# A change to a kernel

A Trainium2 kernel in Tile. Each change is traced through the code before it is run; then its result is given, and at the end why.

## The inputs

From the reference program:

~~~python
kernel_name = 'mk_gnn_preln_d2_gnn_r8_870605'
_drawn_inputs = setup_inputs
def setup_inputs(seed: int=0):
    np.random.seed(seed)
    _w = jnp.asarray
    def _rec_inputs():
        import jax
        import jax.numpy as jnp
        _gk = jax.random.key(seed)
        x = -0.0003019 + 1 * jax.random.normal(jax.random.fold_in(_gk, 1), (2500, 1024), jnp.float32)
        src = jax.random.randint(jax.random.fold_in(_gk, 2), (80000,), 0, 2500, jnp.int32)
        dst = jnp.minimum((2500 * jax.random.uniform(jax.random.fold_in(_gk, 3), (80000,)) ** 2.0).astype(jnp.int32), 19999)
        _o = jnp.argsort(dst, stable=True)
        src = src[_o]
        dst = dst[_o]
        edge_weight = jax.random.uniform(jax.random.fold_in(_gk, 13), (80000,), jnp.float32, 0.0, 0.999998)
        return (x, src, dst, edge_weight)
    x, src, dst, edge_weight = _rec_inputs()
    def _L0_gnn_setup():
        import jax, jax.numpy as jnp
        import numpy as np
        N_NODES = 2500
        N_EDGES = 40000
        F_IN = 1024
        F_OUT = 1024
        key = jax.random.key(seed)
        k1, k2, k3, k4, k5 = jax.random.split(key, 5)
        x = jax.random.normal(k1, (N_NODES, F_IN), dtype=jnp.float32)
        std = 1.0 / np.sqrt(F_OUT)
        W = jax.random.uniform(k2, (F_IN, F_OUT), minval=-std, maxval=std, dtype=jnp.float32)
        edge_w = jax.random.uniform(k3, (N_EDGES,), dtype=jnp.float32)
        src = jax.random.randint(k4, (N_EDGES,), 0, N_NODES, dtype=jnp.int32)
        dst = jax.random.randint(k5, (N_EDGES,), 0, N_NODES, dtype=jnp.int32)
        return {'x': x, 'W': W, 'edge_w': edge_w, 'src': src, 'dst': dst}
    _L0_gnn_all = _L0_gnn_setup()
    _L0_gnn_in = {k: v for k, v in _L0_gnn_all.items() if k in ('W',)}
    del _L0_gnn_all
    def _L1_gnn_setup():
        import jax, jax.numpy as jnp
        import numpy as np
        N = 2500
        E = 40000
        D_IN = 1024
        D_OUT = 1024
        key = jax.random.key(seed)
        k1, k2, k3, k4 = jax.random.split(key, 4)
        x = jax.random.normal(k1, (N, D_IN), dtype=jnp.float32)
        edge_index = jax.random.randint(k2, (2, E), 0, N, dtype=jnp.int64)
        W = jax.random.normal(k3, (D_OUT, D_IN), dtype=jnp.float32) * (1.0 / np.sqrt(D_IN))
        b = jax.random.normal(k4, (D_OUT,), dtype=jnp.float32) * 0.01
        return {'x': x, 'edge_index': edge_index, 'W': W, 'b': b}
    _L1_gnn_all = _L1_gnn_setup()
    _L1_gnn_in = {k: v for k, v in _L1_gnn_all.items() if k in ('W', 'b')}
    del _L1_gnn_all
    return {'x': x, 'src': src, 'dst': dst, 'edge_weight': edge_weight, 'L0_gnn_W': _L0_gnn_in['W'], 'L1_gnn_W': _L1_gnn_in['W'], 'L1_gnn_b': _L1_gnn_in['b']}
def setup_inputs(seed=0):
    import zlib
    import numpy as np
    out = dict(_drawn_inputs(seed))
    spreads = {}
    factors = {'L1_gnn_b': 37.236}
    for name, (base, spread) in spreads.items():
        noise = np.random.default_rng([zlib.crc32(name.encode()), seed]).standard_normal(out[name].shape)
        drawn = base * np.exp(spread * noise) if base else spread * noise
        out[name] = jnp.asarray(drawn.astype(out[name].dtype))
    for name, factor in factors.items():
        out[name] = (out[name] * factor).astype(out[name].dtype)
    return out
~~~

## The kernel

This version passes the check below. Parts that the changes do not touch are left out, as marked.

~~~python
from contextlib import ExitStack
import concourse.bass as bass
import concourse.tile as tile
from concourse import mybir
from concourse.bass import ds
from concourse.masks import make_identity
from concourse._compat import with_exitstack
F32 = mybir.dt.float32
F32R = mybir.dt.float32r
BF = mybir.dt.bfloat16
F16 = mybir.dt.float16
I32 = mybir.dt.int32
U8 = mybir.dt.uint8
AF = mybir.ActivationFunctionType
ALU = mybir.AluOpType
DVE = mybir.EngineType.DVE
P = 128
EPS = 1e-5
NOWHERE = 999.0
TILE_BLOCKS = (146, 62, 48, 41, 36, 33, 30, 28, 27, 25, 24, 23, 22, 21, 21, 20, 20, 19, 19, 10)
WINDOWS = ((4, 10), (3, 11), (2, 10), (2, 11), (2, 12), (2, 13), (2, 14), (2, 15), (2, 16), (2, 17), (2, 18), (2, 18),
           (2, 19), (2, 20), (2, 20), (2, 21), (2, 22), (2, 22), (2, 23), (2, 23))
DENSE = 4
LEAD = 4.0
BEHIND = 5
OPENING = 8
TAIL = 68
ORDER = (3, 4, 5, 6, 2, 7, 8, 9, 1, 10, 11, 12, 13, 0, 14, 15, 16, 17, 18, 19)
@with_exitstack
def direct(
    ctx: ExitStack,
    tc: tile.TileContext,
    xT: bass.AP,
    x: bass.AP,
    src: bass.AP,
    dst: bass.AP,
    edge_weight: bass.AP,
    w0: bass.AP,
    w1t: bass.AP,
    b1: bass.AP,
    out: bass.AP,
    edges: bass.AP,
    missing: bass.AP,
):
    nc = tc.nc
    N, D = x.shape
    E = src.shape[0]
    NT = -(-N // P)
    KC = D // P
    H = D // 2
    NB = E // P
    BC = 5
    BP = NB // BC
    assert NB * P == E and BP * BC == NB and len(TILE_BLOCKS) == NT
    K0 = [sum(TILE_BLOCKS[:t]) for t in range(NT + 1)]
    NBP = K0[NT]
    QC = -(-NBP // P)
    KD = K0[DENSE]
    def rows(t):
        return min(P, N - t * P)
    keep = ctx.enter_context(tc.tile_pool(name="keep", bufs=1))
    dram = ctx.enter_context(tc.tile_pool(name="dram", bufs=1, space=bass.MemoryType.DRAM))
    support = dram.tile([N, D], F32, name="support")
    cnat = dram.tile([NT, NT, P, P], F16, name="cnat")
    x1_d = [dram.tile([P, D], F32, name=f"x1_d{t}") for t in range(NT)]
    hid_d = [dram.tile([P, D], F32, name=f"hid_d{t}") for t in range(NT)]
    ident = keep.tile([P, P], F32, name="ident")
    make_identity(nc, ident)
    ident16 = keep.tile([P, P], F16, name="ident16")
    nc.vector.tensor_copy(ident16, ident)
    iota = keep.tile([P, P], F32, name="iota")
    nc.gpsimd.iota(iota, pattern=[[1, P]], base=0, channel_multiplier=0,
                   allow_small_or_imprecise_dtypes=True)
    ones = keep.tile([P, P], F32, name="ones")
    nc.vector.memset(ones, 1.0)
    eps = keep.tile([P, 1], F32, name="eps")
    nc.vector.memset(eps, EPS)
    dis = keep.tile([P, NT], F32, name="dis")
    deg = keep.tile([P, NT], F32, name="deg")
    zero = keep.tile([P, 1], F32, name="zero")
    nc.vector.memset(zero, 0.0)
    placed = keep.tile([P, 3], F32, name="placed")
    first = ctx.enter_context(ExitStack())
    lay = first.enter_context(tc.tile_pool(name="lay", bufs=1))
    work = first.enter_context(tc.tile_pool(name="work", bufs=2))
    psum = first.enter_context(tc.tile_pool(name="psum", bufs=2, space=bass.MemoryType.PSUM))
    ohs = first.enter_context(tc.tile_pool(name="ohs", bufs=8))
    cpool = first.enter_context(tc.tile_pool(name="cpool", bufs=3))
    wpool = first.enter_context(tc.tile_pool(name="wpool", bufs=1, reuse_waits="tile"))
    sup_ctx = tc.tile_pool(name="sup", bufs=4, side="right")
    sup = sup_ctx.__enter__()
    prep_ctx = tc.tile_pool(name="prep", bufs=1)
    prep = prep_ctx.__enter__()
    def moments(xt, pool):
        stats = pool.tile([P, 2, 6], F32, name="stats")
        for h in range(2):
            nc.vector.bn_stats(stats[:, h, :], xt[:, h * H:(h + 1) * H])
        mv = pool.tile([P, 2], F32, name="mv")
        nc.vector.bn_aggr(mv, stats)
        return mv
    def normed(xt, pool):
        mv = moments(xt, pool)
        rstd = pool.tile([P, 2], F32, name="rstd")
        nc.scalar.activation(rstd[:, 0:1], mv[:, 1:2], AF.Sqrt, bias=eps)
        nc.vector.reciprocal(rstd[:, 0:1], rstd[:, 0:1])
        nc.vector.scalar_tensor_tensor(rstd[:, 1:2], mv[:, 0:1], -1.0, rstd[:, 0:1], op0=ALU.mult, op1=ALU.mult)
        hn = pool.tile([P, D], F32, name="hn")
        nc.scalar.activation(hn, xt, AF.Relu, scale=rstd[:, 0:1], bias=rstd[:, 1:2])
        return hn
    def load_rows(t, pool):
        xt = pool.tile([P, D], F32, name="xt")
        if rows(t) < P:
            nc.vector.memset(xt, 0.0)
        nc.sync.dma_start(xt[:rows(t), :], x[t * P:t * P + rows(t), :])
        return xt
    def load_tile(t):
        xt = load_rows(t, sup)
        hT = sup.tile([P, KC, P], F32, name="hT", bufs=AHEAD + 1)
        if rows(t) < P:
            nc.gpsimd.memset(hT, 0.0)
        nc.sync.dma_start(hT[:, :, :rows(t)], xT[:, t * P:t * P + rows(t)].rearrange("(k p) n -> p k n", p=P))
        return xt, hT
    def transposed_rows(xt, hT):
        mv = moments(xt, sup)
        rstd = sup.tile([P, 1], F32, name="rstd")
        nc.scalar.activation(rstd, mv[:, 1:2], AF.Sqrt, bias=eps)
        nc.vector.reciprocal(rstd, rstd)
        diag = sup.tile([P, P], F32, name="diag", bufs=2)
        nc.vector.tensor_scalar(diag, ident, mv[:, 0:1], None, op0=ALU.mult)
        ps = psum.tile([P, 4, P], F32, name="pT")
        nc.tensor.matmul(ps[:, 0, :], ones, diag, start=True, stop=True)
        nc.vector.tensor_tensor(hT, hT, ps[:, 0:1, :].to_broadcast([P, KC, P]), op=ALU.subtract)
        nc.scalar.activation(hT, hT, AF.Relu)
        return hT, rstd
    AHEAD = 4
    heads = prep.tile([BP, BC, 1], I32, name="heads")
    nc.sync.dma_start(heads, dst.rearrange("(p c e) -> p c e", p=BP, e=P)[:, :, 0:1])
    w0_sb = [wpool.tile([P, D], F32, name=f"w{k}") for k in range(KC)]
    loaded = {}
    for t in range(AHEAD):
        loaded[t] = load_tile(t)
        for k in range(KC) if t < 2 else ():
            nc.sync.dma_start(w0_sb[k][:, t * H:(t + 1) * H], w0[k * P:(k + 1) * P, t * H:(t + 1) * H])
    ready = {t: transposed_rows(*loaded.pop(t)) for t in range(2)}
    tops = prep.tile([P, NT], F32, name="tops")
    nc.gpsimd.iota(tops, pattern=[[P, NT]], base=0, channel_multiplier=0, allow_small_or_imprecise_dtypes=True)
    top = prep.tile([NT, 1], F32, name="top")
    nc.gpsimd.iota(top, pattern=[[0, 1]], base=0, channel_multiplier=P, allow_small_or_imprecise_dtypes=True)
    kio = prep.tile([P, QC], F32, name="kio")
    nc.gpsimd.iota(kio, pattern=[[P, QC]], base=0, channel_multiplier=1, allow_small_or_imprecise_dtypes=True)
    from_tile = prep.tile([P, QC, NT], F32, name="from_tile")
    last = prep.tile([P, 2, NT], F32, name="last")
# ... lines 153 to 156 left out
    tile_row = prep.tile([P, QC], F32, name="tile_row")
    nc.vector.tensor_reduce(tile_row, from_tile, axis=mybir.AxisListType.X, op=ALU.add)
    nc.vector.tensor_scalar(tile_row, tile_row, -1.0, float(P), op0=ALU.add, op1=ALU.mult)
    heads_f = prep.tile([BP, BC], F32, name="heads_f")
    nc.vector.tensor_copy(heads_f, heads.rearrange("p c o -> p (c o)"))
    below = prep.tile([BP, NT, BC], F32, name="below")
    nc.vector.tensor_tensor(below, heads_f[:, None, :].to_broadcast([BP, NT, BC]),
                            tops[:BP, :, None].to_broadcast([BP, NT, BC]), op=ALU.is_lt)
    cnt = prep.tile([BP, NT], F32, name="cnt")
    nc.vector.tensor_reduce(cnt, below, axis=mybir.AxisListType.X, op=ALU.add)
    ps = psum.tile([P, 4, P], F32, name="pT")
    nc.tensor.matmul(ps[:NT, 0, :2], cnt, ones[:BP, :2], start=True, stop=True)
    block = prep.tile([NT, 1], F32, name="block")
    nc.vector.tensor_scalar(block, ps[:NT, 0, 0:1], -1.0, 0.0, op0=ALU.add, op1=ALU.max)
    block_i = prep.tile([NT, 1], I32, name="block_i")
    nc.vector.tensor_copy(block_i, block)
    there = prep.tile([NT, P], I32, name="there")
# ... lines 174 to 176 left out
    there_f = prep.tile([NT, P], F32, name="there_f")
    nc.vector.tensor_copy(there_f, there)
    start = prep.tile([NT, 1], F32, name="start")
    nc.vector.tensor_scalar(there_f, there_f, top, None, op0=ALU.is_lt, op1=ALU.add, accum_out=start)
    nc.vector.scalar_tensor_tensor(start, block, float(P), start, op0=ALU.mult, op1=ALU.add)
    spread = prep.tile([NT, NT], F32, name="spread")
    nc.vector.tensor_scalar(spread, ident[:NT, :NT], start, None, op0=ALU.mult)
    ps = psum.tile([P, 4, P], F32, name="pT")
    nc.tensor.matmul(ps[:, 0, :NT], ones[:NT, :], spread, start=True, stop=True)
    delta = prep.tile([P, NT], F32, name="delta")
    nc.vector.tensor_tensor(delta, ps[:, 0, :NT], last[:, 0], op=ALU.min)
    nc.vector.tensor_sub(delta, delta, last[:, 1])
    step = prep.tile([P, NT], F32, name="step")
# ... lines 190 to 192 left out
    edge_f = prep.tile([P, QC], F32, name="edge_f")
    nc.vector.tensor_reduce(edge_f, from_tile, axis=mybir.AxisListType.X, op=ALU.add)
    nc.vector.scalar_tensor_tensor(edge_f, kio, float(P), edge_f, op0=ALU.mult, op1=ALU.add)
    edge_i = prep.tile([P, QC], I32, name="edge_i")
    nc.vector.tensor_scalar(edge_i, edge_f, 3.0, None, op0=ALU.mult)
    total = lay.tile([P, NT, P], F16, name="total")
    nc.gpsimd.memset(total, 0.0)
    bias = lay.tile([P, D], F32, name="bias")
    src_p = lay.tile([P, QC, P], I32, name="src_p")
    row_p = lay.tile([P, QC, P], F32, name="row_p")
    wgt_p = lay.tile([P, QC, P], F32, name="wgt_p")
    got = prep.tile([P, QC, P, 3], I32, name="got")
    table = edges.rearrange("(k e) c -> k (e c)", e=P)
    for c in range(QC):
        n = min(P, NBP - c * P)
        nc.gpsimd.indirect_dma_start(
            out=got[:n, c].rearrange("p e q -> p (e q)"), out_offset=None, in_=table,
            in_offset=bass.IndirectOffsetOnAxis(ap=edge_i[:n, c:c + 1], axis=1))
    for t in range(2, AHEAD):
        ready[t] = transposed_rows(*loaded.pop(t))
    last_pe = None
    last_count = None
    fences = []
    def on_pe(i):
        nonlocal last_pe
        last_pe = i
        if len(fences) >= BEHIND and fences[-BEHIND] is not None:
            order_behind(i, fences[-BEHIND])
        return i
    def order_behind(i, other):
        tc.add_manual_dep(i.ins, other.ins.name,
                          mybir.DependencyInfo(mybir.DependencyClass.NoSync, mybir.DependencyReason.SCHED_ONLY),
                          reason="order of the steps")
    def product(vT, ws, mm):
        for h in range(2):
            for k in range(KC):
                on_pe(nc.tensor.matmul(mm[:, h, :], vT[:, k, :], ws[k][:, h * H:(h + 1) * H],
                                       start=(k == 0), stop=(k == KC - 1)))
                if k % 2:
                    yield
    def products(t):
        hT, rstd = ready.pop(t)
        mm = psum.tile([P, 2, H], F32, name="mm")
        yield from product(hT, w0_sb, mm)
        row = sup.tile([P, D], F32, name="row", bufs=2)
        nc.scalar.activation(row, mm.rearrange("p h d -> p (h d)"), AF.Copy, scale=rstd)
        nc.sync.dma_start(support[t * P:t * P + rows(t), :], row[:rows(t), :])
    for t in range(2):
        for _ in products(t):
            pass
    got_f = prep.tile([P, 2, QC, P], F32, name="got_f")
    for i, to in enumerate((row_p, src_p, wgt_p)):
        for c0 in range(0, QC, 4):
            ps = psum.tile([P, 4, P], F32, name="pT")
            m = min(4, QC - c0)
            for c in range(c0, c0 + m):
                n = min(P, NBP - c * P)
                if i == 2:
                    v = got[:n, c, :, 2].bitcast(F32)
                else:
                    v = got_f[:n, i, c, :]
                    if i == 0:
                        nc.vector.tensor_scalar(v, got[:n, c, :, i], tile_row[:n, c:c + 1], None, op0=ALU.subtract)
                    else:
                        nc.vector.tensor_copy(v, got[:n, c, :, i])
                nc.tensor.transpose(ps[:, c - c0, :n], v, ident[:n, :n])
# ... lines 259 to 266 left out
    head = prep.tile([P, P], F32, name="head")
    nc.vector.memset(head, 0.0)
    nc.vector.memset(head[0:1, :], 1.0)
    second = prep.tile([P, NBP - K0[2]], F32, name="second")
# ... lines 271 to 275 left out
    roof = prep.tile([P, NBP], F32, name="roof")
    for t in range(NT):
        nc.gpsimd.memset(roof[:, K0[t]:K0[t + 1]], float(P - WINDOWS[t][1]))
    first_row = prep.tile([P, NBP], F32, name="first_row")
    for a in range(0, NBP, 4 * P):
        n = min(4 * P, NBP - a)
        ps = psum.tile([P, 4, P], F32, name="pT")
        ps = ps.rearrange("p a b -> p (a b)")
        nc.tensor.matmul(ps[:, :n], head, row_p[:, a:a + n], start=True, stop=True)
        nc.vector.scalar_tensor_tensor(first_row[:, a:a + n], ps[:, :n], 0.0, roof[:, a:a + n],
                                       op0=ALU.max, op1=ALU.min)
    groups = {}
    NG = 0
    for t in range(NT):
        g = WINDOWS[t][0]
        groups[t] = [(NG + i, k, min(k + g, K0[t + 1])) for i, k in enumerate(range(K0[t], K0[t + 1], g))]
        NG += len(groups[t]) + -len(groups[t]) % 4
    base = prep.tile([P, NBP], F32, name="base")
    nc.vector.tensor_copy(base, first_row)
    base_i = lay.tile([1, NG], I32, name="base_i")
    nc.vector.memset(base_i, 0)
    for t in range(NT):
# ... lines 298 to 300 left out
        for a, n, m, g0 in ((a, n, g, g0), (a + n * g, int((b - a) % g > 0), (b - a) % g, g0 + n)):
            if n:
                v = first_row[:, a:a + n * m].rearrange("p (n g) -> p n g", g=m)
                nc.vector.tensor_copy(base_i[0:1, g0:g0 + n], v[0:1, :, 0])
                for q in range(1, m) if t < 2 else ():
                    nc.vector.tensor_copy(base[:, a:a + n * m].rearrange("p (n g) -> p n g", g=m)[:, :, q], v[:, :, 0])
    a = K0[2]
# ... lines 308 to 310 left out
    inside = prep.tile([P, NBP], F32, name="inside")
# ... lines 312 to 314 left out
    part = prep.tile([P, NBP], I32, name="part")
    hi_t = prep.tile([P, NBP], F32, name="hi_t")
    low = lay.tile([P, NBP], F32, name="low")
    nc.vector.tensor_scalar(part, src_p[:, :NBP], 7, None, op0=ALU.arith_shift_right)
    nc.vector.tensor_copy(hi_t, part)
    nc.vector.tensor_scalar(part, src_p[:, :NBP], P - 1, None, op0=ALU.bitwise_and)
    nc.vector.tensor_copy(low, part)
    key = lay.tile([P, NBP], F32, name="key")
    wide = prep.tile([P, NBP], F32, name="wide")
    for t in range(NT):
        nc.gpsimd.memset(wide[:, K0[t]:K0[t + 1]], float(WINDOWS[t][1]))
    off = prep.tile([P, NBP], F32, name="off")
# ... lines 327 to 334 left out
    wpart = lay.tile([P, 3, KD], F32, name="wpart")
    wb = prep.tile([P, KD], BF, name="wb")
    rest = wgt_p[:, :KD]
    for i in range(2):
        nc.vector.tensor_copy(wb, rest)
        nc.vector.tensor_copy(wpart[:, i], wb)
        nc.vector.tensor_sub(wpart[:, 2], rest, wpart[:, i])
        rest = wpart[:, 2]
    iota16 = lay.tile([P, 512], F16, name="iota16")
    nc.gpsimd.iota(iota16, pattern=[[1, 512]], base=0, channel_multiplier=0,
                   allow_small_or_imprecise_dtypes=True)
    prep_ctx.__exit__(None, None, None)
    dpool = first.enter_context(tc.tile_pool(name="dense", bufs=DENSE, reuse_waits="tile"))
    KW = NT * max(w for _, w in WINDOWS)
# ... lines 349 to 352 left out
    def count_group(t, g, a, b):
        nonlocal last_count
        w = WINDOWS[t][1]
        if t not in counts:
            counts[t] = cpool.tile([P, NT, P], F16, name="counts")
            nc.scalar.copy(counts[t].rearrange("p t w -> p (t w)"), zero.to_broadcast([P, NT * P]))
            nc.vector.tensor_copy(counts[t][:, t, :rows(t)], ident[:, :rows(t)])
            if t < DENSE:
                dense[t] = dpool.tile([P, NT, P], F32, name="dense")
# ... lines 362 to 367 left out
        cb = psum.tile([P, 512], F32, name="cb")
        ab = []
        for k in range(a, b):
            oh_low = ohs.tile([P, P], BF, name="oh_low")
            nc.vector.tensor_scalar(oh_low, iota16[:, :P], low[:, k:k + 1], None, op0=ALU.is_equal)
            oh_key = ohs.tile([P, KW], BF, name="oh_key")
# ... lines 374 to 376 left out
                cb[:, :NT * w], oh_low, oh_key[:, :NT * w], start=(k == a), stop=(k == b - 1))
            if t < DENSE:
                wl = ohs.tile([P, 3, P], BF, name="wl")
                for i in range(3):
                    nc.scalar.activation(wl[:, i, :], oh_low, AF.Copy, scale=wpart[:, i, k:k + 1])
                ab.append((wl, oh_key))
        to = counts[t][:, :, ds(v, w)]
        nc.vector.tensor_tensor(to, cb[:, :NT * w].rearrange("p (t w) -> p t w", w=w), to, op=ALU.add)
        if t < DENSE:
            for j, (wl, oh_key) in enumerate(ab):
                for i in range(3):
                    last_count = nc.tensor.matmul(
                        cb[:, 256:256 + NT * w], wl[:, i, :], oh_key[:, :NT * w],
                                     start=(j == 0 and i == 0), stop=(j == len(ab) - 1 and i == 2))
            to = dense[t][:, :, ds(v, w)]
            nc.vector.tensor_tensor(to, cb[:, 256:256 + NT * w].rearrange("p (t w) -> p t w", w=w), to,
                                    op=ALU.add)
        if b == K0[t + 1]:
            nc.vector.tensor_tensor(total, counts[t], total, op=ALU.add)
            to_store.append([6, t])
    PE, V, S = range(3)
    clock = [0.0, 0.0, 0.0]
    def takes(pe=0.0, v=0.0, s=0.0):
        for i, us in enumerate((pe, v, s)):
            clock[i] += us
        clock[PE] = max(clock[PE], clock[V] - LEAD, clock[S] - LEAD)
        for i in (V, S):
            clock[i] = max(clock[i], clock[PE] - LEAD)
    to_count = [[(t, *g) for t in part for g in groups[t]]
                for part in ([t for t in ORDER if t < DENSE], [t for t in ORDER if t >= DENSE])]
    def left(queue):
        return sum(b - a for _, _, a, b in queue)
    def count_next(queue):
        t, g, a, b = queue.pop(0)
        count_group(t, g, a, b)
        n, wide = b - a, NT * WINDOWS[t][1]
        one, add = 0.31 + 0.0003 * wide, 0.1 + 0.001 * wide
        if t < DENSE:
            takes(0.5 * n, 1.2 * (one * n + 2 * add), 0.92 * n)
        else:
            takes((0.05 + 0.0005 * wide) * n, 1.2 * (one * n + add))
        if b == K0[t + 1]:
            takes(v=2.0, s=2.5)
    def store_counts(late=True):
        for entry in to_store:
            entry[0] -= 1
        while to_store and (to_store[0][0] <= 0 or not late):
            t = to_store.pop(0)[1]
            i = nc.sync.dma_start(cnat[:, t].rearrange("k p d -> p k d"), counts[t])
            if late:
                order_behind(i, last_pe)
    def count(pe=0.0, v=0.0, s=0.0, least=None):
        fences.append(last_count)
        takes(pe, v, s)
        store_counts()
        while any(to_count):
            dense_first = to_count[0] and (not to_count[1] or clock[S] <= clock[V])
            if not (least is not None and left(to_count[1]) > least) and (
                    clock[V] > clock[PE] or clock[S] > clock[PE] and not to_count[1]):
                break
            count_next(to_count[0 if dense_first else 1])
    def count_all(t):
        for queue in to_count:
            while any(g[0] == t for g in queue):
                count_next(queue)
    for t in range(2, NT):
        if t + 2 >= AHEAD and t + 2 < NT:
            ready[t + 2] = transposed_rows(*load_tile(t + 2))
            takes(0.3, 4.2, 1.4)
        for _ in products(t):
            (count if t >= 4 else takes)(1.75)
        takes(s=1.2)
    sup_ctx.__exit__(None, None, None)
    gpool = first.enter_context(tc.tile_pool(name="gather", bufs=2, side="right", reuse_waits="tile"))
    def transposed(v, into):
        for k0 in range(0, KC, 4):
            pT = psum.tile([P, 4, P], F32, name="pT")
            for k in range(4):
                nc.tensor.transpose(pT[:, k, :], v[:, (k0 + k) * P:(k0 + k + 1) * P], ident)
            nc.scalar.copy(into[:, k0:k0 + 4, :], pT)
            yield 0.7, 0.0, 0.6
    PIECES = 11
    def finish(t, sums=None):
        if sums is None:
            xt = work.tile([P, D], F32, name="xt")
            nc.sync.dma_start(xt, x1_d[t])
        else:
            xt = load_rows(t, work)
            nc.vector.tensor_add(xt, sums.rearrange("p h d -> p (h d)"), xt)
            nc.sync.dma_start(x1_d[t], xt)
            yield 0.0, 1.25, 0.0
        hn = normed(xt, work)
        yield 0.0, 2.2, 1.5
        vT = work.tile([P, KC, P], F32, name="vT")
        yield from transposed(hn, vT)
        hid = work.tile([P, D], F32, name="hn")
        for h in range(2):
            mm = psum.tile([P, 4, P], F32, name="pT").rearrange("p a b -> p (a b)")
            for k in range(KC):
                on_pe(nc.tensor.matmul(mm, vT[:, k, :], w1_sb[k][:, h * H:(h + 1) * H],
                                       start=(k == 0), stop=(k == KC - 1)))
                if k % 2 and k < KC - 1:
                    yield 1.75, 0.0, 0.0
            nc.vector.tensor_add(hid[:, h * H:(h + 1) * H], mm, bias[:, h * H:(h + 1) * H])
            if h == 0:
                yield 1.75, 0.65, 0.0
        nc.sync.dma_start(hid_d[t], hid)
        yield 1.75, 0.65, 0.0
    def gathered(t, sums):
        n = TILE_BLOCKS[t]
        for j in range(n):
            k = K0[t] + j
            msg = gpool.tile([P, D], F32, name="msg", bufs=8)
            nc.gpsimd.indirect_dma_start(
                out=msg, out_offset=None, in_=support,
                in_offset=bass.IndirectOffsetOnAxis(ap=src_p[:, k:k + 1], axis=0))
            oh = gpool.tile([P, P], F32R, name="oh_r", bufs=3)
            nc.vector.tensor_scalar(oh, iota, row_p[:, k:k + 1], None, op0=ALU.is_equal)
            hi = gpool.tile([P, D], F32R, name="hi")
            nc.scalar.activation(hi, msg, AF.Copy, scale=wgt_p[:, k:k + 1])
            lo = gpool.tile([P, D], F32R, name="lo")
            nc.vector.scalar_tensor_tensor(lo, msg, wgt_p[:, k:k + 1], hi.bitcast(F32),
                                           op0=ALU.mult, op1=ALU.subtract)
            for v in (hi, lo):
                for h in range(2):
                    i = nc.tensor.matmul(
                        sums[:, h, :], oh, v[:, h * H:(h + 1) * H],
                        start=(j == 0 and v is hi), stop=(j == n - 1 and v is lo))
                    if v is hi and h == 0:
                        on_pe(i)
            yield 0.92, 1.47, 1.16
    last_load = None
    def multiplied(ts):
        nonlocal last_load
        for t in ts:
            count_all(t)
        for h in range(2):
            sums = psum.tile([P, 2, H], F32, name="mm")
            cols = slice(h * H, (h + 1) * H)
            for k0 in range(0, NT, 2):
                msg = gpool.tile([P, 2, H], F32, name="msg", bufs=8)
                if rows(k0 + 1) == P:
                    last_load = nc.gpsimd.dma_start(
                        msg, support[k0 * P:(k0 + 2) * P, cols].rearrange("(k p) d -> p k d", p=P))
                else:
                    for k in (k0, k0 + 1):
                        last_load = nc.gpsimd.dma_start(msg[:rows(k), k - k0], support[k * P:k * P + rows(k), cols])
                for k in (k0, k0 + 1):
                    for i, t in enumerate(ts):
                        m = nc.tensor.matmul(sums[:, i, :], dense[t][:rows(k), k, :], msg[:rows(k), k - k0],
                                             start=(k == 0), stop=(k == NT - 1))
                        if i == 0:
                            on_pe(m)
                    if k == NT - 1:
                        xt = work.tile([P, 2, H], F32, name="xt")
                        for i, t in enumerate(ts):
                            nc.sync.dma_start(xt[:, i], x[t * P:(t + 1) * P, cols])
                        nc.vector.tensor_add(xt, sums, xt)
                        for i, t in enumerate(ts):
                            nc.sync.dma_start(x1_d[t][:, cols], xt[:, i])
                        takes(v=1.25)
                        if h == 1:
                            waiting.extend(finish(t) for t in ts)
                    yield 1.75, 0.0, 0.0
    thick, thin = [t for t in ORDER if t < DENSE], [t for t in ORDER if t >= DENSE]
    blocks = sum(TILE_BLOCKS[t] for t in thin)
    plan = [True] * OPENING
    stretch = [0] * OPENING
    done = 0
    for t in thin:
        n = TILE_BLOCKS[t]
        done += n
        m = min(DENSE * NT, OPENING + -(-(DENSE * NT - OPENING) * done // (blocks - TAIL))) - sum(plan)
        inner = max(m - 2, 0)
        for j in range(n):
            plan.append(False)
            plan += [True] * ((j + 1) * inner // n - j * inner // n)
        plan += [True] * (m - inner)
        stretch += [n + m] + [0] * (n + m - 1)
    assert sum(plan) == DENSE * NT
    waiting = []
    todo = left(to_count[1])
    w1_sb = []
    def blocks_of(tiles):
        for t in tiles:
            sums = psum.tile([P, 2, H], F32, name="mm")
            for j, took in enumerate(gathered(t, sums)):
                if j == TILE_BLOCKS[t] - 1:
                    rest = finish(t, sums)
                    takes(*next(rest))
                    waiting.append(rest)
                yield took
    def rows_of(tiles):
        for i in range(0, DENSE, 2):
            yield from multiplied(tiles[i:i + 2])
    kinds = {True: rows_of(thick), False: blocks_of(thin)}
    pieces = rate = 0.0
    for i, is_dense in enumerate(plan):
        if stretch[i]:
            rate = 1.1 * PIECES * min(max(len(waiting), 1), 2) / stretch[i]
        took = next(kinds[is_dense])
        if i == OPENING:
            for k in range(KC):
                w1_sb.append(wpool.tile([P, D], F32, name=f"w{k}"))
        if i >= OPENING and (i - OPENING) < KC:
            order_behind(nc.sync.dma_start(w1_sb[i - OPENING], w1t[(i - OPENING) * P:(i - OPENING + 1) * P, :]),
                         last_load)
        if i == OPENING + KC:
            nc.sync.dma_start(bias, b1.rearrange("(o d) -> o d", o=1).to_broadcast([P, D]))
        pieces = min(pieces + rate, 2.0) if waiting else 0.0
        while pieces >= 1 and waiting:
            piece = next(waiting[0], None)
            if piece is None:
                waiting.pop(0)
                continue
            takes(*piece)
            pieces -= 1
        count(*took, least=todo * (1 - 1.05 * (i + 1) / len(plan)))
    for steps in kinds.values():
        for _ in steps:
            assert False
    for queue in to_count:
        while queue:
            count_next(queue)
    store_counts(late=False)
    for rest in waiting:
        for _ in rest:
            pass
    nc.vector.tensor_reduce(deg, total, axis=mybir.AxisListType.X, op=ALU.add)
    nc.vector.tensor_scalar(dis, deg, 1.0, None, op0=ALU.max)
    nc.scalar.activation(dis, dis, AF.Sqrt)
    nc.vector.reciprocal(dis, dis)
    nc.vector.tensor_reduce(placed[:, 1:2], deg, axis=mybir.AxisListType.X, op=ALU.add)
    over = lay.tile([P, NT], F32, name="over")
    nc.vector.tensor_scalar(over, deg, 2048.0, None, op0=ALU.is_gt)
    nc.vector.tensor_reduce(placed[:, 2:3], over, axis=mybir.AxisListType.X, op=ALU.add)
    ps = psum.tile([P, 4, P], F32, name="pT")
    nc.tensor.matmul(ps[:, 0, :3], ones, placed, start=True, stop=True)
    lost = lay.tile([1, 3], F32, name="lost")
    for i, n in enumerate((E, E + N, 0)):
        nc.vector.tensor_scalar(lost[:, i:i + 1], ps[0:1, 0, i:i + 1], float(n), None, op0=ALU.not_equal)
    nc.vector.tensor_add(lost[:, 0:1], lost[:, 0:1], lost[:, 1:2])
    nc.vector.tensor_add(missing, lost[:, 0:1], lost[:, 2:3])
    first.close()
    lay = ctx.enter_context(tc.tile_pool(name="lay2", bufs=1, reuse_waits="tile"))
    work = ctx.enter_context(tc.tile_pool(name="work2", bufs=2, reuse_waits="tile"))
    psum = ctx.enter_context(tc.tile_pool(name="psum2", bufs=2, space=bass.MemoryType.PSUM, reuse_waits="tile"))
    his, los = {}, {}
    for t in ORDER:
        hf = work.tile([P, D], F32, name="rows", bufs=3)
        nc.sync.dma_start(hf, hid_d[t])
        his[t] = lay.tile([P, D], F32R, name=f"hi{t}")
        nc.scalar.activation(his[t], hf, AF.Copy, scale=dis[:, t:t + 1])
        los[t] = lay.tile([P, D], F32R, name=f"lo{t}")
        nc.vector.scalar_tensor_tensor(los[t], hf, dis[:, t:t + 1], his[t].bitcast(F32),
                                       op0=ALU.mult, op1=ALU.subtract)
    def counts_of(r):
        cT = work.tile([P, NT, P], F16, name="cT")
        nc.sync.dma_start_transpose(out=cT.rearrange("p t s -> p (t s)"), in_=cnat[r].rearrange("t p d -> (t p) d"))
        bT = work.tile([P, NT, P], F32R, name="bT")
        nc.scalar.copy(bT, cT)
        return bT
    def row(r, mm):
        xh = work.tile([P, D], F32, name="rows", bufs=3)
        nc.sync.dma_start(xh, x1_d[r])
        nc.vector.scalar_tensor_tensor(xh, mm.rearrange("p h d -> p (h d)"), dis[:, r:r + 1], xh,
                                       op0=ALU.mult, op1=ALU.add)
        nc.sync.dma_start(out[r * P:r * P + rows(r), :], xh[:rows(r), :])
    for rs in [(0, 1)] + [(r,) for r in range(2, NT)]:
        bTs = [counts_of(r) for r in rs]
        mms = [psum.tile([P, 2, H], F32, name="mm2", bufs=3) for r in rs]
        for k in ORDER:
            for bT, mm in zip(bTs, mms):
                for v in (his[k], los[k]):
                    for h in range(2):
                        nc.tensor.matmul(mm[:, h, :], bT[:rows(k), k, :], v[:rows(k), h * H:(h + 1) * H],
                                         start=(k == ORDER[0] and v is his[k]),
                                         stop=(k == ORDER[-1] and v is los[k]))
        for r, mm in zip(rs, mms):
            row(r, mm)
def kernel_body(tc, edges, xT, *args):
    with tc.tile_pool(name="flag", bufs=1) as flag:
        missing = flag.tile([1, 1], I32, name="missing_any")
        direct(tc, xT, *args, edges, missing)
        lost = tc.nc.values_load(missing, min_val=0, max_val=3,
                                 skip_runtime_bounds_check_because="a sum of three comparisons")
        with tc.If(lost > 0):
            general(tc, *args)
@with_exitstack
def general(
    ctx: ExitStack,
    tc: tile.TileContext,
    x: bass.AP,
    src: bass.AP,
    dst: bass.AP,
    edge_weight: bass.AP,
    w0: bass.AP,
    w1t: bass.AP,
    b1: bass.AP,
    out: bass.AP,
):
    nc = tc.nc
    N, D = x.shape
    E = src.shape[0]
    NT = -(-N // P)
    KC = D // P
    C = E // P
    assert C * P == E and KC * P == D
    NB = (E + NT * (P - 1)) // P
    NB += -NB % 4
    FA = max(a for a in range(1, 33) if NB % a == 0)
    def rows(t):
        return min(P, N - t * P)
    const = ctx.enter_context(tc.tile_pool(name="const", bufs=1))
    wpool = ctx.enter_context(tc.tile_pool(name="wpool", bufs=1))
    work = ctx.enter_context(tc.tile_pool(name="work", bufs=2))
    dram = ctx.enter_context(tc.tile_pool(name="dram", bufs=1, space=bass.MemoryType.DRAM))
    psum = ctx.enter_context(tc.tile_pool(name="psum", bufs=2, space=bass.MemoryType.PSUM))
    support = dram.tile([N, D], F32, name="support")
    hidden = dram.tile([N, D], F32, name="hidden")
    rec1_d = dram.tile([P * NB, 3], I32, name="rec1_d")
    rec2_d = dram.tile([P * NB, 2], I32, name="rec2_d")
    ident = const.tile([P, P], F32, name="ident")
    make_identity(nc, ident)
    iota = const.tile([P, P], F32, name="iota")
    nc.gpsimd.iota(iota, pattern=[[1, P]], base=0, channel_multiplier=0,
                   allow_small_or_imprecise_dtypes=True)
    diff = const.tile([P, P], I32, name="diff")
    nc.gpsimd.iota(diff, pattern=[[1, P]], base=0, channel_multiplier=-1)
    before = const.tile([P, P], F32, name="before")
    nc.vector.tensor_scalar(before, diff, 0.0, None, op0=ALU.is_gt)
    ones = const.tile([P, P], F32, name="ones")
    nc.vector.memset(ones, 1.0)
    eps = const.tile([P, 1], F32, name="eps")
    nc.vector.memset(eps, EPS)
    dis = const.tile([P, NT], F32, name="dis")
    bias = const.tile([P, D], F32, name="bias")
    acc = const.tile([P, NT, D], F32, name="acc")
    tile_of = [const.tile([1, NB], I32, name=f"tile_of{i}") for i in range(2)]
    packed1 = const.tile([P, C, 3], I32, name="packed1", tag="rec1")
    packed2 = const.tile([P, C, 2], I32, name="packed2", tag="rec2")
    off2 = const.tile([P, C], I32, name="off2")
    def load_w(w):
        t = wpool.tile([P, KC, D], F32, name="w")
        for k in range(KC):
            nc.scalar.dma_start(t[:, k, :], w[k * P:(k + 1) * P, :])
        return t
    def normed_product(t, w):
        stats = work.tile([P, 2, 6], F32, name="stats")
        for h in range(2):
            nc.vector.bn_stats(stats[:, h, :], acc[:, t, h * (D // 2):(h + 1) * (D // 2)])
        mv = work.tile([P, 2], F32, name="mv")
        nc.vector.bn_aggr(mv, stats)
        rstd = work.tile([P, 1], F32, name="rstd")
        nc.scalar.activation(rstd, mv[:, 1:2], AF.Sqrt, bias=eps)
        nc.vector.reciprocal(rstd, rstd)
        hn = work.tile([P, D], F32, name="hn")
        nc.vector.tensor_scalar(hn, acc[:, t, :], mv[:, 0:1], rstd, op0=ALU.subtract, op1=ALU.mult)
        hT = work.tile([P, KC, P], F32, name="hT")
        for k0 in range(0, KC, 4):
            pT = psum.tile([P, 4, P], F32, name="pT")
# ... lines 738 to 740 left out
        mm = psum.tile([P, 2, D // 2], F32, name="mm", bufs=3)
# ... lines 742 to 746 left out
    spool_ctx = tc.tile_pool(name="sort", bufs=1)
    spool = spool_ctx.__enter__()
    dst_i = spool.tile([P, C], I32, name="dst_i")
    nc.sync.dma_start(dst_i, dst.rearrange("(p c) -> p c", p=P))
    src_i = spool.tile([P, C], I32, name="src_i")
    nc.sync.dma_start(src_i, src.rearrange("(p c) -> p c", p=P))
    wt = spool.tile([P, C], F32, name="wt")
# ... lines 754 to 761 left out
    for rec_d, words in ((rec1_d, 3), (rec2_d, 2)):
        pad = spool.tile([P, NB // FA, words], I32, name=f"pad{words}")
# ... lines 764 to 769 left out
    blocks = spool.tile([1, NB], F32, name="blocks")
    nc.gpsimd.iota(blocks, pattern=[[1, NB]], base=0, channel_multiplier=0,
                   allow_small_or_imprecise_dtypes=True)
    def sort(key, off, local, tile_row):
        part = spool.tile([P, C], I32, name="part")
        nc.vector.tensor_scalar(part, key, P - 1, None, op0=ALU.bitwise_and)
        nc.vector.tensor_copy(local, part)
        nc.vector.tensor_scalar(part, key, 7, None, op0=ALU.arith_shift_right)
        tf = spool.tile([P, C], F32, name="tf")
        nc.vector.tensor_copy(tf, part)
        cnt = spool.tile([P, NT], F32, name="cnt")
        for b in range(NT):
            mask = spool.tile([P, C], BF, name="mask", bufs=2)
            nc.vector.tensor_scalar(mask, tf, float(b), None, op0=ALU.is_equal, op1=ALU.add,
                                    accum_out=cnt[:, b:b + 1])
        ps = psum.tile([P, 4, P], F32, name="pT")
        nc.tensor.matmul(ps[:, 0, :NT], before, cnt, start=True, stop=True)
        nc.tensor.matmul(ps[:, 1, :NT], ones, cnt, start=True, stop=True)
        blk_i = spool.tile([P, NT], I32, name="blk_i")
        nc.vector.tensor_scalar(blk_i, ps[:, 1, :NT], float(P - 1), None, op0=ALU.add)
        nc.vector.tensor_scalar(blk_i, blk_i, 7, None, op0=ALU.arith_shift_right)
        blk = spool.tile([P, NT], F32, name="blk")
        nc.vector.tensor_copy(blk, blk_i)
        end = spool.tile([P, NT], F32, name="end")
        nc.vector.tensor_tensor_scan(end, ones[:, :NT], blk, 0.0, op0=ALU.mult, op1=ALU.add)
        start = spool.tile([P, NT], F32, name="start")
# ... lines 796 to 798 left out
        slot = spool.tile([P, C], F32, name="slot")
        nc.vector.memset(slot, 0.0)
        for b in range(NT):
            mask = spool.tile([P, C], BF, name="mask", bufs=2)
            nc.vector.tensor_scalar(mask, tf, float(b), None, op0=ALU.is_equal)
            run = spool.tile([P, C], F32, name="run")
# ... lines 805 to 808 left out
        nc.vector.tensor_copy(off, slot)
        nc.vector.tensor_scalar(part, off, P - 1, None, op0=ALU.bitwise_and)
        nc.vector.tensor_scalar(off, off, 7, None, op0=ALU.arith_shift_right)
        nc.vector.scalar_tensor_tensor(off, part, float(NB), off, op0=ALU.mult, op1=ALU.add)
        nc.vector.tensor_scalar(tile_row, blocks, end[0:1, 0:1], None, op0=ALU.is_ge)
        for b in range(1, NT - 1):
# ... lines 815 to 817 left out
    def scatter(rec_d, off, packed, c, group):
        i = nc.gpsimd.indirect_dma_start(
            out=rec_d, out_offset=bass.IndirectOffsetOnAxis(ap=off[:, c:c + 1], axis=0),
            in_=packed[:, c, :], in_offset=None)
        tc.declare_no_dep(i.ins, group=group, reason="each edge has a slot of its own")
        tc.add_to_no_dep_group(group, i.ins)
        return i
    def load_records(words, rec_d, scatters):
        rec = const.tile([P, NB, words], I32, name=f"rec{words}", tag="rec1" if words == 3 else "rec2")
        i = nc.sync.dma_start(rec.rearrange("p k w -> p (k w)"),
                              rec_d.rearrange("(p k) w -> p (k w)", p=P))
        for s in scatters:
            tc.add_manual_dep(i.ins, s.ins.name,
                              mybir.DependencyInfo(mybir.DependencyClass.Sync, mybir.DependencyReason.DATA),
                              reason="records of every edge")
        return rec
    off1 = spool.tile([P, C], I32, name="off1")
# ... lines 835 to 838 left out
    for t in range(NT):
        mm = normed_product(t, w_sb)
        sup = work.tile([P, D], F32, name="rowsout")
# ... lines 842 to 846 left out
    deg = psum.tile([P, 4, P], F32, name="pT")
    G = 10
    for c0 in range(0, C, G):
        g = min(G, C - c0)
        in_local = spool.tile([P, G, P], BF, name="in_local", bufs=2)
        nc.vector.tensor_tensor(in_local[:, :g, :], iota[:, None, :].to_broadcast([P, g, P]),
                                local2[:, c0:c0 + g, None].to_broadcast([P, g, P]), op=ALU.is_equal)
        in_tile = spool.tile([P, G, NT], BF, name="in_tile", bufs=2)
# ... lines 855 to 862 left out
    gpool = ctx.enter_context(tc.tile_pool(name="gather", bufs=6))
    def tiles_of(k, row):
        return nc.values_load_multi_w_load_instructions(
            row[0:1, k:k + 4], engines=[DVE], min_val=0, max_val=NT - 1,
            skip_runtime_bounds_check_because="a count over NT - 1 comparisons")[1]
    def aggregate(k, v, table, rec, weighted):
        msg = gpool.tile([P, D], F32, name="msg")
# ... lines 870 to 872 left out
        onehot = gpool.tile([P, P], F32, name="onehot")
        local = rec[:, k, 1:2].bitcast(F32)
        if weighted:
            nc.vector.tensor_scalar(onehot, iota, local, rec[:, k, 2:3].bitcast(F32),
                                    op0=ALU.is_equal, op1=ALU.mult)
        else:
            nc.vector.tensor_scalar(onehot, iota, local, None, op0=ALU.is_equal)
        mm = psum.tile([P, 2, D // 2], F32, name="mm", bufs=3)
# ... lines 881 to 883 left out
        mm = mm.rearrange("p h d -> p (h d)")
        to = acc[:, ds(v, 1), :].rearrange("p o d -> p (o d)")
        if weighted:
            nc.vector.tensor_add(to, mm, to)
        else:
            nc.vector.scalar_tensor_tensor(to, mm, dis[:, ds(v, 1)], to, op0=ALU.mult, op1=ALU.add)
    w_sb = load_w(w1t)
    scatters = []
    for k in range(NB):
# ... lines 893 to 895 left out
        if k < C:
            scatters.append(scatter(rec2_d, off2, packed2, k, "by_src"))
    rec2 = load_records(2, rec2_d, scatters)
    for t in range(NT):
        mm = normed_product(t, w_sb)
        h = work.tile([P, D], F32, name="rowsout")
# ... lines 902 to 912 left out
_INS = ["x", "src", "dst", "edge_weight", "L0_gnn_W", "L1_gnn_W", "L1_gnn_b"]
def kernel(**inputs):
# ... lines 915 to 919 left out
    for name in _INS:
# ... lines 921 to 925 left out
        args.append(nc.dram_tensor(f"in_{name}", a.shape, mybir.dt.from_np(a.dtype), kind="ExternalInput").ap())
# ... lines 927 to 929 left out
    edges = nc.dram_tensor("in_edges", edges.shape, I32, kind="ExternalInput").ap()
    arrays["in_xT"] = np.ascontiguousarray(np.asarray(inputs["x"]).T)
    xT = nc.dram_tensor("in_xT", arrays["in_xT"].shape, F32, kind="ExternalInput").ap()
    args.append(nc.dram_tensor("out_0", inputs["x"].shape, F32, kind="ExternalOutput").ap())
# ... lines 934 to 938 left out
~~~

## The check

Each version is built for the chip and then run in the instruction-level simulator with its race detector on. The run must end, and the outputs must be finite and agree with the reference within bounds. A version can fail by a data race, a semaphore race, a deadlock, NaN or inf, wrong values, a read of memory that it has not written, or a refusal by the build. The simulator fills memory that was never written with NaN and refuses most reads of bytes that still belong to an earlier tile. Tile gives a tile its slot at its first write; tiles of one tag take their slots in the order in which the code first writes them, while other ready work may be reordered; a deadlock over slots is found when the kernel is built.

## Change 1, to the kernel above

~~~diff
--- before.py
+++ after.py
@@ -24,7 +24,7 @@
 LEAD = 4.0
 BEHIND = 5
 OPENING = 8
-TAIL = 68
+TAIL = 48
 ORDER = (3, 4, 5, 6, 2, 7, 8, 9, 1, 10, 11, 12, 13, 0, 14, 15, 16, 17, 18, 19)
 @with_exitstack
 def direct(
@@ -455,7 +455,7 @@
                 nc.tensor.transpose(pT[:, k, :], v[:, (k0 + k) * P:(k0 + k + 1) * P], ident)
             nc.scalar.copy(into[:, k0:k0 + 4, :], pT)
             yield 0.7, 0.0, 0.6
-    PIECES = 11
+    PIECES = 8
     def finish(t, sums=None):
         if sums is None:
             xt = work.tile([P, D], F32, name="xt")
@@ -469,6 +469,8 @@
         yield 0.0, 2.2, 1.5
         vT = work.tile([P, KC, P], F32, name="vT")
         yield from transposed(hn, vT)
+        products_left.append(second_rows(t, vT))
+    def second_rows(t, vT):
         hid = work.tile([P, D], F32, name="hn")
         for h in range(2):
             mm = psum.tile([P, 4, P], F32, name="pT").rearrange("p a b -> p (a b)")
@@ -507,7 +509,7 @@
             yield 0.92, 1.47, 1.16
     last_load = None
     def multiplied(ts):
-        nonlocal last_load
+        nonlocal last_load, pending
         for t in ts:
             count_all(t)
         for h in range(2):
@@ -537,6 +539,7 @@
                         takes(v=1.25)
                         if h == 1:
                             waiting.extend(finish(t) for t in ts)
+                            pending += PIECES * len(ts)
                     yield 1.75, 0.0, 0.0
     thick, thin = [t for t in ORDER if t < DENSE], [t for t in ORDER if t >= DENSE]
     blocks = sum(TILE_BLOCKS[t] for t in thin)
@@ -554,10 +557,12 @@
         plan += [True] * (m - inner)
         stretch += [n + m] + [0] * (n + m - 1)
     assert sum(plan) == DENSE * NT
-    waiting = []
+    waiting, products_left = [], []
+    pending = 0
     todo = left(to_count[1])
     w1_sb = []
     def blocks_of(tiles):
+        nonlocal pending
         for t in tiles:
             sums = psum.tile([P, 2, H], F32, name="mm")
             for j, took in enumerate(gathered(t, sums)):
@@ -565,15 +570,16 @@
                     rest = finish(t, sums)
                     takes(*next(rest))
                     waiting.append(rest)
+                    pending += PIECES
                 yield took
     def rows_of(tiles):
         for i in range(0, DENSE, 2):
             yield from multiplied(tiles[i:i + 2])
     kinds = {True: rows_of(thick), False: blocks_of(thin)}
-    pieces = rate = 0.0
+    pieces = rate = parts = 0.0
     for i, is_dense in enumerate(plan):
         if stretch[i]:
-            rate = 1.1 * PIECES * min(max(len(waiting), 1), 2) / stretch[i]
+            rate = min(pending - (3 if i + stretch[i] < len(plan) else 0), 14) / stretch[i]
         took = next(kinds[is_dense])
         if i == OPENING:
             for k in range(KC):
@@ -583,14 +589,20 @@
                          last_load)
         if i == OPENING + KC:
             nc.sync.dma_start(bias, b1.rearrange("(o d) -> o d", o=1).to_broadcast([P, D]))
-        pieces = min(pieces + rate, 2.0) if waiting else 0.0
-        while pieces >= 1 and waiting:
-            piece = next(waiting[0], None)
-            if piece is None:
+        pieces = min(pieces + rate, 2.0)
+        while pieces >= 1 and products_left:
+            takes(*next(products_left[0]))
+            pieces, pending = pieces - 1, pending - 1
+            if pending % PIECES == 0:
+                assert next(products_left.pop(0), None) is None
+        parts = parts + 0.7 if waiting else 0.0
+        while parts >= 1 and waiting:
+            part = next(waiting[0], None)
+            if part is None:
                 waiting.pop(0)
                 continue
-            takes(*piece)
-            pieces -= 1
+            takes(*part)
+            parts -= 1
         count(*took, least=todo * (1 - 1.05 * (i + 1) / len(plan)))
     for steps in kinds.values():
         for _ in steps:
@@ -600,6 +612,9 @@
             count_next(queue)
     store_counts(late=False)
     for rest in waiting:
+        for _ in rest:
+            pass
+    for rest in products_left:
         for _ in rest:
             pass
     nc.vector.tensor_reduce(deg, total, axis=mybir.AxisListType.X, op=ALU.add)
~~~

### Trace

1. The diff, hunk by hunk.
 - `TAIL` 68 to 48: changes `m`, hence `plan` and `stretch`.
 - `PIECES` 11 to 8.
 - `finish` ends after `transposed(hn, vT)` with `products_left.append(second_rows(t, vT))`. The w1 products become their own generator, using tags `vT`, `hn` (for `hid`) and PSUM tag `pT`.
 - `multiplied` and `blocks_of` add to `pending`.
 - `rate` comes from `pending`. `pieces` now drives `products_left`, and `parts` (0.7 a step) drives `waiting`.
 - The end drains `waiting`, then `products_left`.

2. Names. `nonlocal pending` in both generators binds to the `pending` of `direct`, set to 0 before any generator runs. `products_left` exists before the first `next`. Both resolve.

3. Does PIECES = 8 match? `second_rows` yields at k = 1, 3, 5 and once after the add, for each h: 4 + 4 = 8. `pending` grows in eights, so `pending % PIECES == 0` holds exactly after the eighth piece of the head generator. The following `next(..., None)` returns None, so the assert holds.

4. The plan. Thin blocks sum to 378, so the divisor is 330.
 - Running totals 36, 69, 99, 127, 154, 179 give dense totals 16, 24, 30, 36, 42, 48.
 - m is therefore 8, 8, 6, 6, 6, 6 for tiles 4 to 9.
 - Stretch lengths are 44, 41, 36, 34, 33, 31.
 - Tile 16 (done = 330) reaches 80, so `assert sum(plan) == DENSE * NT` holds.

5. When does the first dense pair finish? `multiplied` yields 2 x 20 = 40 times a pair, so the pair (3, 2) ends on dense step 40. Before tile 8's stretch 36 are done, so it is the 4th dense step there. With n = 27 and inner = 4, that step sits right after block j = 26 (7, 14, 21, 27 are the increments). Position 29 of the stretch starts `finish(8)`. Position 30 runs `waiting.extend(finish(t) for t in ts)` for 3 and 2. Three finishes stand in `waiting` together.

6. Product pace up to there.
 - Tile 4's stretch: `pending` = 0, rate = -3/44, so `pieces` ends at -3.
 - Tile 5's stretch: `pending` = 8, rate 5/41. `pieces` reaches 1 at about step 33, so one or two pieces of tile 4 are issued (the second depends on rounding).
 - Tile 6's stretch: about 11 to 13 pieces at 11/36 or 12/36. Tile 4 is done and tile 5 has about 5 pieces.
 - Tile 7's stretch: about 8 pieces. Tile 5 done, tile 6 about 5.
 - Tile 8's stretch: about 8 more. Tile 6 done, tile 7 about 5.
 The "-3" leaves roughly three pieces of the preceding tile at the ends of the stretches of tiles 6, 7 and 8.

7. Is `vT` safe until then? The tag has two slots (`work` has `bufs=2`). The transposes of vT6 come at the end of tile 6's stretch, by when vT4's products are all issued. The same holds for vT7 against vT5 and vT8 against vT6. In these stretches at most two `vT` are live in code order, so this closes.

8. Around tile 8's end, by `parts`:
 - position 29: 0.7. Position 30: 1.4, normed(8). Position 31: 1.1, first transposed half of 8. Position 32: 0.8.
 - Tile 9's stretch, s0: 1.5, second half of 8. s1: 1.2, `finish(8)` ends and is queued, then normed(3).
 - s3: first half of 3. s4: second half of 3.
 - s5 or s6: `finish(3)` ends, normed(2).
 - s7: first half of 2. s8: second half of 2. The rounding at s5 does not change s7 and s8.

9. Products over the same steps. At s0 `pending` is about 3 + 8 + 16 = 27, so rate = min(24, 14)/31 = 0.4516. Nine steps give 4.06 plus a carry of at most about 1, so 4 or 5 pieces. About three finish tile 7. Tile 8 has had one or two of its eight when the second half of vT2 is written. One piece either way in step 6 does not change this: the h = 1 half of tile 8 begins only at its fifth piece.

10. Can three `vT` be live without harm? In code order vT8 and vT3 both have readers still to come when `nc.scalar.copy(into[:, k0:k0 + 4, :], pT)` first writes vT2. That write needs the slot of vT8 or vT3, and a tile is released only after all its accessors, the later-coded matmuls of `second_rows` included. Ready work may be reordered, so the question is whether those matmuls can go first.

11. They need PSUM slots. `mm = psum.tile([P, 4, P], F32, name="pT")` in `second_rows` shares the tag `pT` (two slots) with `transposed`. Tiles of one tag are first written in code order:
 - pT for vT2, k0 = 0: transposed into, its only reader is the copy into vT2.
 - pT for vT2, k0 = 4: likewise.
 - later in code: pT for the h = 1 half of tile 8.
 Both `pT` slots are held by tiles whose copies wait for a `vT` slot. Freeing vT8 needs tile 8's h = 1 matmuls, which need a `pT` slot. Freeing vT3 needs its own products, whose `pT` tiles come still later. The cycle is copy into vT2 -> release of vT8 -> h = 1 matmuls of tile 8 -> `pT` slot -> copy into vT2.

12. Could another route break it? No other tile bears the tag `pT` in between with an independent release that would give a third slot. Any `pT` tile of tile 8's h = 0 half merely frees a slot that the vT2 transposes take in turn. The fixed order within the tag bars the h = 1 tile from overtaking. The old code issued all products of a tile before the next finish's transposes, so it never formed this chain.

13. Remaining places.
 - Tag `hn`: `waiting` runs one finish at a time and `products_left` one `hid` at a time, so at most one `hn` and one `hid` are live. That fits two slots.
 - `w1_sb` is filled at i = 8, and products start long after.
 - `xt`: xt8 is read by `normed` at position 30, just after `multiplied` takes its own `xt`. Two are live, which fits.
 - The final drain would issue everything for `hid_d` before phase two reads it.
 - Left-out lines of `count_group` use the `cb` tag in what is printed and do not bear on the cycle.

14. Weighing. Arithmetic, assert, names and data flow hold. The one fault is the two-slot `vT` with deferred readers, tied to the two-slot `pT` in fixed order. It follows from the static plan rather than from timing. The forecast is a deadlock over slots found at build, near the first step of tile 9's stretch.

Verdict before the run: it deadlocks (chance of passing: 5 in 100).

### Result

The version deadlocked.

~~~text
DeadlockException: Deadlock detected!
Tile vT_10263 (needed by I-10269, InstTensorCopy from kernel.py::456) is waiting for a slot of tag 'vT' (without tag= or offset=, a tile's tag is its name) of pool 'work' (bufs=2); all of that tag's slots are held by vT_10038, vT_10185.
Tile pT_10460 (needed by I-10461, InstMatmult from kernel.py::478) is waiting for a slot of tag 'pT' (without tag= or offset=, a tile's tag is its name) of pool 'psum' (bufs=2); all of that tag's slots are held by pT_10264, pT_10300.
Tile xt_12144 (needed by I-12145, InstDMACopy from kernel.py::535) is waiting for a slot of tag 'xt' (without tag= or offset=, a tile's tag is its name) of pool 'work' (bufs=2); all of that tag's slots are held by xt_11253, xt_11806.
Tile mm_12271 (needed by I-12274, InstMatmult from kernel.py::528) is waiting for a slot of tag 'mm' (without tag= or offset=, a tile's tag is its name) of pool 'psum' (bufs=2); all of that tag's slots are held by mm_10033, mm_11883.
Tile hi_12401 (needed by I-12402, InstActivation from kernel.py::498) is waiting for a slot of tag 'hi' (without tag= or offset=, a tile's tag is its name) of pool 'gather' (bufs=2); all of that tag's slots are held by hi_12367, hi_12387.
Tile oh_r_12413 (needed by I-12414, InstTensorScalarPtr from kernel.py::496) is waiting for a slot of tag 'oh_r' (without tag= or offset=, a tile's tag is its name) of pool 'gather' (bufs=3); all of that tag's slots are held by oh_r_12365, oh_r_12385, oh_r_12399.
Tile msg_12483 (needed by I-12486, InstDMACopy from kernel.py::492) is waiting for a slot of tag 'msg' (without tag= or offset=, a tile's tag is its name) of pool 'gather' (bufs=8); all of that tag's slots are held by msg_12272, msg_12308, msg_12395, msg_12409, msg_12425, msg_12439, msg_12453, msg_12469.
If the tiles on a line above must be live at the same time, raise bufs= for their tag or give some of them another tag.
  line 949, in kernel: with tile.TileContext(nc) as tc:
~~~

## Trying a fix

Steps 10 and 11 found this fault. `vT_10263`, written by the copy at line 456, finds both slots held by `vT_10038` and `vT_10185`. `pT_10460`, needed by the product at line 478, finds `pT_10264` and `pT_10300` ahead of it. A repair must code the oldest tile's products before a third `vT` is written, in the final drain too.

~~~diff
--- before.py
+++ after.py
@@ -457,4 +457,10 @@
             yield 0.7, 0.0, 0.6
     PIECES = 8
+    def next_product():
+        nonlocal pieces, pending
+        takes(*next(products_left[0]))
+        pieces, pending = pieces - 1, pending - 1
+        if pending % PIECES == 0:
+            assert next(products_left.pop(0), None) is None
     def finish(t, sums=None):
         if sums is None:
@@ -468,4 +474,6 @@
         hn = normed(xt, work)
         yield 0.0, 2.2, 1.5
+        while len(products_left) > 1:
+            next_product()
         vT = work.tile([P, KC, P], F32, name="vT")
         yield from transposed(hn, vT)
@@ -592,8 +600,5 @@
         pieces = min(pieces + rate, 2.0)
         while pieces >= 1 and products_left:
-            takes(*next(products_left[0]))
-            pieces, pending = pieces - 1, pending - 1
-            if pending % PIECES == 0:
-                assert next(products_left.pop(0), None) is None
+            next_product()
         parts = parts + 0.7 if waiting else 0.0
         while parts >= 1 and waiting:
~~~

At most one older product generator remains when a new `vT` is written, so no more than two are live in code order; the final drain passes the same guard. Early pieces are charged to `pieces` and `pending`, so the eight-piece assert still holds. Tag `hn` carries one `hn` and one `hid`, and `pT` one transpose and one product tile. No space is added. The remaining risk is an `xt` overlap, but `parts` empties `waiting` within about 13 steps, shorter than the stretches following the dense pairs. Chance of passing: 88 in 100.

The patched version passed the check.

The run confirms that the patched version builds and passes the check; it was not run on a chip. The patch cures the fault by changing the order of the code, with both slot counts kept. The "must" above is too strict. The message itself names other ways, more `bufs` or another tag, which were not tried. What the patch breaks in the cycle is that tile 8's h = 1 `pT` tile stands behind the `pT` tiles that fill `vT_10263`. At s3 of change 1 a third `vT`, tile 3's, is also written before tile 7's last products are coded, and it does no harm, because tile 7's h = 1 `pT` tile stands earlier in the code. It gives up even spacing: before tile 2's `vT` seven or eight of tile 8's eight pieces are issued in one step, and the debt in `pieces` holds back later ones. The final drain is guarded by the same loop, though no run tested that use alone.

## Why change 1 failed

The deciding rule is in the statement of the check and in the message: tiles of one tag take slots in code order, and a tag with two slots cannot serve a third tile while the readers that would free one stand later in the code and themselves wait for slots held by tiles that wait for the third.

In the first kernel `finish` issued all products itself before the next finish's transposes, which protected both tags.

On a chip. The build stops while the instructions are being ordered, so no program exists and nothing reaches a chip.

The trace in hindsight. The forecast was right. Steps 9 to 11 decided it. The result settles step 12's doubt: no other route frees a slot. The gap from pT_10300 to pT_10460, against about 20 ids a step between vT_10185 and vT_10263, fits an h = 1 tile several steps later. Recounted and holding: 8 yields, divisor 330, stretches 44, 41, 36, 34, 33, 31, `pending` 27, rate 14/31.

Step 14 is false in place: "near the first step of tile 9's stretch". By step 8's own count, vT2 is first written at s7, the eighth step, and the h = 1 product it blocks comes later still.

To carry over. When a change splits a generator so that a tile is filled in one queue and read in another, count how many such tiles are live in code order at the worst pile-up, and check whether their readers need slots of a second tag that are held by tiles feeding the one still waiting.
